# A change to a kernel

A Trainium2 kernel in raw Bass. Each change is traced through the code before it is run; then its result is given, and at the end why.

## The inputs

From the reference program:

~~~python
kernel_name = 'mk_decoder_postln_d1_seqx_r8_5a9664'
~~~

The reference program's inputs, by name, type and shape:

~~~text
x: float32 [64, 64, 128]
ctx_1024: float32 [64, 64, 128]
L0_attn_mask: bool [4, 256]
L0_attn_W_qk: float32 [128, 1024]
L0_attn_W_v: float32 [128, 128]
L0_attn_W_out: float32 [128, 128]
L0_attn_b_out: float32 [128]
L0_attn_conv: float32 [8, 21]
L0_xattn_w_igate: float32 [4, 384]
L0_xattn_b_igate: float32 [4]
L0_xattn_w_fgate: float32 [4, 384]
L0_xattn_b_fgate: float32 [4]
L0_xattn_ln_weight: float32 [128]
L0_ffn_shared_up: float32 [1, 128, 512]
L0_ffn_shared_down: float32 [1, 512, 128]
L0_ffn_routed_up: float32 [8, 128, 512]
L0_ffn_routed_down: float32 [8, 512, 128]
L0_ffn_router_w: float32 [128, 8]
~~~

## The kernel

This version passes the check below. Parts that the changes do not touch are left out, as marked.

~~~python
import concourse.bass as bass
from concourse import mybir
from contextlib import ExitStack
F32 = mybir.dt.float32
F32R = mybir.dt.float32r
BF16 = mybir.dt.bfloat16
I32 = mybir.dt.int32
ALU = mybir.AluOpType
ACT = mybir.ActivationFunctionType
AX = mybir.AxisListType
P = 128
B, S, D = 64, 64, 128
NT = B * S // P
GT = 4
NG = NT // GT
W = GT * P
H, DQ = 8, 64
# ... lines 18 to 20 left out
FF, E = 512, 8
# ... lines 22 to 28 left out
RT = 2 * GT
# ... lines 30 to 34 left out
        self.eng, self.sem, self.base, self.n = eng, sem, 0, 0
# ... lines 36 to 39 left out
    def start(self, base):
        self.base, self.n = base, 0
# ... lines 42 to 44 left out
def spread(ap, shape):
    return ap.unsqueeze(len(shape) - 1).broadcast_to(shape)
def decoder_layer(nc, x, ctx_in, w_qk, w_v, w_out, b_out, conv, w_ig, b_ig, w_fg, b_fg, ln_w,
                  sh_up, sh_down, ro_up, ro_down, router_w, out):
    es = ExitStack()
    def sb(name, shape, dt=F32):
# ... lines 51 to 57 stand in the diff
    conv_pad = nc.dram_tensor("conv_pad", (H, P), F32, kind="Internal").ap()
    slots = nc.dram_tensor("slots", (E * REG + SLOT_TILES * P, ROW), F32, kind="Internal").ap()
    routed = nc.dram_tensor("routed", (2 * B * S + DUMP * P, D), F32, kind="Internal").ap()
    tkr = sb("tkr", [P, NT, ROW])
    tok = tkr[:, :, 0:D]
    x2T = sb("x2T", [P, NT * P])
    wup = sb("wup", [P, E * FF])
    wdn = sb("wdn", [P, E * FC * D])
    sup = sb("sup", [P, FF])
    sdn = sb("sdn", [P, FC, D])
    ident = sb("ident", [P, P])
# ... lines 69 to 71 left out
    causal = sb("causal", [P, NH * S], BF16)
    eps = sb("eps", [P, 1])
# ... lines 74 to 81 stand in the diff
    cin = sb("cin", [H, 2 * MAXPOS + 1])
    bias = sb("bias", [P, H, S])
    gw = sb("gw", [2 * NH, 3 * D])
# ... lines 85 to 89 left out
    lnw = sb("lnw", [P, D])
    rw = sb("rw", [P, E])
# ... lines 92 to 102 stand in the diff
    rden = sb("rden", [P, GT, H])
    o = sb("o", [P, D])
    oT = sb("oT", [P, P])
    res = sb("res", [P, GT, D])
    stats = sb("stats", [P, GT, 6])
    mv = sb("mv", [P, GT, 2])
    lnv = sb("lnv", [P, GT])
# ... lines 110 to 116 stand in the diff
    vals = [sb(f"vals{n}", [P, GT, NH, DH + 1]) for n in range(2)]
    fpre = sb("fpre", [P, P])
# ... lines 119 to 125 left out
    keep_s = sb("keep_s", [P, 2, S])
    drop_s = sb("drop_s", [P, 2, S])
# ... lines 128 to 181 left out
    shT = [qblk[a][:, :, :, :].rearrange("p n h s -> p (n h s)").rearrange("p (c w) -> p c w", w=W) for a in range(2)]
    NX = 8
    xr = [zbuf[:, n * ROW:(n + 1) * ROW] for n in range(NX)]
    yr = [zbuf[:, NX * ROW + n * D:NX * ROW + (n + 1) * D] for n in range(4)]
    xrT = cT[0][:, 0:2 * P].rearrange("p (a d) -> p a d", a=2)
    wst = prob[:, 0:2, :]
# ... lines 188 to 195 stand in the diff
    rstd1_ok x2_ok bsteps x2T_ps lg_ps lg_ok lmax_ok lexp_ok tokb_ok lnd_ok fl_ps hlw_ok
    tk_ok x2e_ok shift_ok rsteps hotb_ok rank_ps rk_ok slot_ok cnt_ok toff_ok st_pad iota_ok
# ... lines 198 to 204 left out
    def g4(t):
        return bass.ds(t, GT)
# ... lines 207 to 217 left out
    block = es.enter_context(nc.Block())
    @block.sync
    def _(sp):
        def load_x(g):
            r = slice(g * GT, g * GT + GT)
            if g > 0:
# ... lines 224 to 231 stand in the diff
                         (bf[:, :], bass.AP(tensor=b_fg.tensor, offset=0, ap=[[0, P // NH], [1, NH], [1, 1]])),
                         (rw[:, :], router_w),
                         (lnw[:, :], bass.AP(tensor=ln_w.tensor, offset=0, ap=[[0, P], [1, D]]))):
# ... lines 235 to 238 left out
        sp.dma_start(hankel, bass.AP(tensor=conv_pad.tensor, offset=0, ap=[[1, S], [P, H], [1, S]])).then_inc(s["ld_hank"], 16)
        for g in range(1, NG):
            load_x(g)
        sp.wait_ge(s["pre_ok"], 1)
        for n in range(SLOT_TILES // DUMP):
            rows = slice(E * REG + n * DUMP * P, E * REG + (n + 1) * DUMP * P)
# ... lines 245 to 251 stand in the diff
            if g > 0:
                sp.wait_ge(s["cT_ps"], g)
            sp.dma_start(cs[:, :, :], ctx_tok[:, g * GT:g * GT + GT, :]).then_inc(s["cs_ok"], 16)
        def second_copy(g):
            r = slice(g * GT, g * GT + GT)
            sp.wait_ge(s["x2_ok"], GT * g + GT)
            if g > 0:
                sp.wait_ge(s["tk_ok"], 16 * g)
            sp.dma_start(tk1[:, r, 0:D], tok[:, r, :]).then_inc(s["tk_ok"], 16)
# ... lines 261 to 266 stand in the diff
                context(g + 5)
        sp.wait_ge(s["cnt_ok"], 1)
# ... lines 269 to 286 left out
        for g in range(NG):
# ... lines 288 to 290 left out
            for k, y in enumerate((y0, y1)):
                sp.dma_start(y[:, r, :], routed[k * B * S:(k + 1) * B * S, :].rearrange("(p t) d -> p t d", t=NT)[:, r, :])\
                    .then_inc(ld_y[g], 16)
        for g in range(NG):
            r = slice(g * GT, g * GT + GT)
# ... lines 296 to 299 left out
    @block.gpsimd
    def _(pool):
# ... lines 302 to 311 stand in the diff
        st(pool.tensor_copy(identb[:, :], ident[:, :]))
        st(pool.memset(flip[:, :], 0.0))
        st(pool.affine_select(out=flip[:, :].rearrange("p (a s) -> p a s", a=2), in_=flip[:, :].rearrange("p (a s) -> p a s", a=2),
                              compare_op=ALU.not_equal, fill=1.0, base=1 - S, pattern=[[0, 2], [1, S]], channel_multiplier=1))
        st(pool.memset(causal[:, :], 0.0))
        for a in range(2):
            v = causal[a * S:(a + 1) * S, :].rearrange("p (h s) -> p h s", h=NH)
            st(pool.affine_select(out=v, in_=v, compare_op=ALU.is_ge, fill=-BIG, base=0,
                                  pattern=[[0, NH], [1, S]], channel_multiplier=-1))
# ... lines 321 to 328 stand in the diff
            st(pool.affine_select(out=v, in_=v, compare_op=ALU.is_ge, fill=0.0, base=-h * DH, pattern=[[0, DH]], channel_multiplier=1))
            st(pool.affine_select(out=v, in_=v, compare_op=ALU.is_ge, fill=0.0, base=(h + 1) * DH - 1, pattern=[[0, DH]], channel_multiplier=-1))
        st(pool.tensor_tensor(cen[:, :], cen[:, :], ident[:, :], ALU.add))
        st(pool.iota(io_e[:, :], [[-1, E]], base=E, channel_multiplier=0, allow_small_or_imprecise_dtypes=True))
        st(pool.iota(io_128[:, :], [[P, NT]], base=0, channel_multiplier=0, allow_small_or_imprecise_dtypes=True))
        st(pool.iota(io_reg[:, :], [[REG, E]], base=0, channel_multiplier=0, allow_small_or_imprecise_dtypes=True))
# ... lines 335 to 358 stand in the diff
                pool.wait_ge(s["res1_ok"], g)
            pool.tensor_tensor(hlw[:, :, :].rearrange("p (k h) d -> p k (h d)", k=GT),
                               hst[g % 2][:, :, :].rearrange("p (k h) d -> p k (h d)", k=GT),
                               lnw[:, :].unsqueeze(1).broadcast_to([P, GT, D]), ALU.mult).then_inc(s["hlw_ok"], 1)
# ... lines 363 to 369 left out
        pool.wait_ge(s["s_ps"], NT)
        pool.iota(tk1[:, :, :].bitcast(I32)[:, :, DEST], [[1, NT]], base=B * S, channel_multiplier=NT).then_inc(s["iota_ok"], 1)
# ... lines 372 to 378 left out
        with pool.Fori(0, SLOT_TILES // NX) as i:
            for n in range(NX):
                pause(pool, s["y_ok"], NX * i + n + 1, s["passed_pool"])
                pool.indirect_dma_start(routed, bass.IndirectOffsetOnAxis(ap=xr[n][:, :].bitcast(I32)[:, DEST:DEST + 1], axis=0),
# ... lines 383 to 400 stand in the diff
        def pT_evac(g, k):
            act.wait_ge(s["pT_ps"], GT * g + k + 1)
# ... lines 403 to 409 stand in the diff
            act.wait_ge(ln_sem, count)
            act.activation(r_out, ln_out, ACT.Exp, scale=-0.5).then_inc(r_sem, 1)
        def v_evac(g, first):
            act.wait_ge(s["v_ps"], g + 1)
            if not first:
                act.wait_ge(s["av_ps"], GT * g)
            for half in range(2):
                r = slice(half * S, half * S + S)
                act.activation(vblk[r, :, half, 0:DV], bank[7][r, :].rearrange("p (n d) -> p n d", d=DV),
                               ACT.Copy).then_inc(s["v_ok"], 1)
        def turned_x(g):
            act.wait_ge(s["x1T_ps"], g + 1)
            act.activation(xTp[g % 2][:, :], x_bank(g)[:, :], ACT.Copy).then_inc(s["x1T_ok"], 1)
        def turned_ctx(g):
            act.wait_ge(s["cT_ps"], g + 1)
            act.activation(cT[g % 2][:, :], c_bank(g)[:, :], ACT.Copy).then_inc(s["cT_ok"], 1)
        def queries(g, h):
            r = slice(h * DH, (h + 1) * DH)
            act.activation(qblk[g % 2][r, :, h, :], x_bank(g)[r, :].rearrange("p (n s) -> p n s", s=S),
                           ACT.Copy).then_inc(s["qblk_ok"], 1)
        def values(g):
            act.wait_ge(s["vc_ps"], g + 1)
            act.activation(vals[g % 2][:, :, :, 0:DH], c_bank(g)[:, :].rearrange("p (k h d) -> p k h d", k=GT, h=NH),
                           ACT.Copy).then_inc(s["vals_ok"], 1)
        def gates(g):
            act.wait_ge(s["g_ps"], g + 1)
            act.activation(flog[:, :], bank[7][:, 0:P], ACT.Abs, bias=bf[:, 0:1]).then_inc(s["fabs_ok"], 1)
            act.activation(fpre[:, :], bank[7][:, 0:P], ACT.Identity, bias=bf[:, 0:1])
            act.wait_ge(s["fabs_ok"], g + 1)
            act.activation(flog[:, :], flog[:, :], ACT.Exp, scale=-1.0).then_inc(s["fexp_ok"], 1)
            act.wait_ge(s["fexp_ok"], g + 1)
            act.activation(flog[:, :], flog[:, :], ACT.Ln, bias=1.0).then_inc(s["flog_ok"], 1)
        def maxima(g):
            act.wait_ge(s["mrow_ok"], g + 1)
            act.activation(emx[:, :], mrow[:, :], ACT.Exp, scale=-1.0).then_inc(s["emx_ok"], 1)
# ... lines 445 to 521 stand in the diff
            act.wait_ge(s["x2T_ps"], g + 1)
            act.activation(x2T[:, g * W:(g + 1) * W], bank[2][:, :], ACT.Copy).then_inc(s["x2e_ok"], 1)
# ... lines 524 to 526 left out
        def floors(g):
            act.wait_ge(s["fl_ps"], g + 1)
            act.activation(floor[g % 2][:, :, :], bank[7][:, 2 * P:3 * P].rearrange("p (k r) -> p k r", k=GT)[:, :, 0:NH],
                           ACT.Copy).then_inc(s["floor_ok"], 1)
# ... lines 531 to 535 left out
        def heads_keep(g):
# ... lines 537 to 539 left out
            for j in range(2):
                act.activation(hst[g % 2][:, 8 * j:8 * j + 8, :], heads_of(j), ACT.Copy).then_inc(s["h_ok"], 1)
        def squares(g):
            for j in range(2):
                act.activation(hsq[:, 8 * j:8 * j + 8, :], heads_of(j), ACT.Square).then_inc(s["hsq_ok"], 1)
            act.activation(nsq[:, :], nrm[:, :, :].rearrange("p k h -> p (k h)"), ACT.Square, scale=LN_EPS ** 0.5,
                           bias=neps[:, 0:1]).then_inc(s["nsq_ok"], 1)
        def rsqrt_h(g):
# ... lines 548 to 550 left out
            act.activation(hrs[:, :], hln[:, :], ACT.Exp, scale=-0.5).then_inc(s["hrs_ok"], 1)
        def rsqrt_x(g):
            rsqrt(s["mv1_ok"], GT * g + GT, mv[:, :, 1], lnv[:, :], s["lnv1_ok"], rstd[:, :], s["rstd1_ok"], g + 1)
        def group_b(g):
            now, before, last = 0 <= g < NG, 0 <= g - 1 < NG, 0 <= g - 2 < NG
# ... lines 556 to 621 left out
        def last_rstd(g):
            r = slice(g * GT, g * GT + GT)
            act.wait_ge(s["mv2_ok"], GT * g + GT)
            act.activation(lnf[:, r], mvf[:, r, 1], ACT.Ln, bias=eps[:, 0:1]).then_inc(s["lnv2_ok"], 1)
            act.wait_ge(s["lnv2_ok"], g + 1)
            act.activation(rstdf[:, r], lnf[:, r], ACT.Exp, scale=-0.5).then_inc(s["rstd2_ok"], 1)
        def last_act(g):
            act.wait_ge(s["shift_ok"], min(g + 1, NG - 1))
            for t in range(g * GT, g * GT + A_TILES[g][0]):
                m = act.activation(fin[:, t, :], total(t), ACT.Identity, scale=rstdf[:, t:t + 1], bias=shift[:, t:t + 1])
# ... lines 632 to 637 left out
        last_act(NG - 1)
# ... lines 639 to 702 stand in the diff
        def prob_turn(g, k):
            pe.wait_ge(s["exp_ok"], GT * g + k + 1)
            pe.wait_ge(s["pT_ok"], GT * g + k + 1)
            for j in range(4):
                m = pe.transpose(bank[6][:, j * P:(j + 1) * P], prob[:, k, j * P:(j + 1) * P], ident[:, :])
# ... lines 708 to 776 stand in the diff
            pe.wait_ge(s["cs_ok"], 16 * (g + 1))
            for k in range(GT):
                m = pe.transpose(c_bank(g)[:, k * P:(k + 1) * P], cs[:, k, :], ident[:, :])
            m.then_inc(s["cT_ps"], 1)
        def turn_x(g):
            if g > 0:
                pe.wait_ge(s["qblk_ok"], NH * g)
            pe.wait_ge(s["x1_ok"], GT * g + GT)
            for k in range(GT):
                m = pe.transpose(x_bank(g)[:, k * P:(k + 1) * P], tok[:, g * GT + k, :], ident[:, :])
            m.then_inc(s["x1T_ps"], 1)
        def centred(g):
            for k in range(GT):
                m = mm(c_bank(g)[:, k * P:(k + 1) * P], cT[g % 2][:, k * P:(k + 1) * P], cen[:, :], start=True, stop=True)
            m.then_inc(s["vc_ps"], 1)
        def gates(g):
# ... lines 793 to 796 left out
            for ty in range(2):
                for n, src in enumerate((xTp[g % 2], cT[g % 2])):
                    for k in range(GT):
# ... lines 800 to 815 stand in the diff
        def qk(g, k):
# ... lines 817 to 861 left out
        def ranks(r):
# ... lines 863 to 866 left out
            mm(bank[2][:, RT * E:2 * RT * E], onesb[:, :], hb, start=True, stop=True).then_inc(s["rank_ps"], 1)
        def group_b(g):
            now, last = 0 <= g < NG, 0 <= g - 2 < NG
# ... lines 870 to 891 left out
            if last:
                router(g - 2)
            if second:
# ... lines 895 to 901 stand in the diff
        def sh_up_mm(g):
            for c in range(FC):
                if g >= 1:
                    pe.wait_ge(s["sh_ok"], FC * (g - 1) + c + 1)
                mm(bank[SH_BANK[c]][:, :], sup[:, c * P:(c + 1) * P], x2T[:, g * W:(g + 1) * W],
# ... lines 907 to 937 left out
        def turn(t, n, i):
# ... lines 939 to 941 left out
            pe.transpose(bank[n % 2][:, 0:P], xr[n % NX][:, 0:D], ident[:, :]).then_inc(s["xr_ps"], 1)
# ... lines 943 to 977 left out
        def sums(g):
# ... lines 979 to 981 left out
            mm(bank[FIN_BANK[g]][:, :], ident[:, :], y1[:, r, :], start=False, stop=True, skip_group_check=True).then_inc(s["tot_ps"], 1)
# ... lines 983 to 987 left out
        pe.wait_ge(s["ld_wup"], 16)
# ... lines 989 to 1001 left out
    def _(dve):
        tt, tsc, stt = dve.tensor_tensor, dve.tensor_scalar, dve.scalar_tensor_tensor
        dve.sem_inc(s["res_ok"], GT)
        dve.sem_inc(s["pT_ok"], 1)
        st = Steps(dve, s["vsteps"])
        dve.wait_ge(s["ld_conv"], 16)
        lo = S - 1 - MAXPOS
        nn = 2 * MAXPOS + 1
        dve.tensor_copy(cpad[:, lo:lo + nn], cin[:, :]).then_inc(s["cpad_ok"], 1)
        dve.tensor_copy(cpad[:, 0:lo], cin[:, 0:1].broadcast_to([H, lo])).then_inc(s["cpad_ok"], 1)
        dve.tensor_copy(cpad[:, lo + nn:P], cin[:, nn - 1:nn].broadcast_to([H, P - lo - nn])).then_inc(s["cpad_ok"], 1)
        st(dve.memset(eps[:, :], LN_EPS))
        st(dve.memset(onesb[:, :], 1.0))
        st(dve.memset(one8[:, :], 1.0))
# ... lines 1016 to 1025 stand in the diff
        st(dve.memset(keep_s[:, :, 0], 0.0))
        st(dve.memset(drop_s[:, :, :], 0.0))
        st(dve.memset(drop_s[:, :, 0], -BIG))
        st(dve.memset(neps[:, :], LN_EPS ** 0.5 * 1e-6))
        st(dve.memset(segm[:, :, :], 1.0))
# ... lines 1031 to 1037 stand in the diff
        dve.wait_ge(s["gwT_ps"], 1)
        st(dve.tensor_copy(gwT[:, :, :], bank[6][:, 0:24].rearrange("p (a b) -> p a b", a=3)))
        st(tt(gwT[:, 1, :], gwT[:, 1, :], gwT[:, 2, :], ALU.add))
        for n in range(2):
            for ty, cols in ((0, NH), (1, 0)):
                st(dve.tensor_copy(wg[n][:, ty, :].rearrange("p (j h) -> p j h", h=NH),
                                   gwT[:, n, cols:cols + NH].unsqueeze(1).broadcast_to([P, HR // NH, NH])))
        dve.wait_ge(s["const_p"], 3)
        st(dve.tensor_reduce(row[:, :], ident[:, :].rearrange("p (k r) -> p r k", k=GT)[:, 0:2 * NH, :], AX.X, ALU.add))
        st(dve.tensor_reduce(a_mul[:, :], row[:, 0:NH], AX.X, ALU.add))
        st(dve.tensor_reduce(a_add[:, :], row[:, NH:2 * NH], AX.X, ALU.add))
        st(tsc(a_add[:, :], a_add[:, :], -1.0, None, ALU.mult))
        dve.sem_inc(s["gw_ok"], 1)
        def layernorm(g, mv_sem, rstd_sem, src, dst, done):
            dve.wait_ge(rstd_sem, g + 1)
            for k in range(GT):
                tsc(dst[:, k, :], src[:, k, :], mv[:, k, 0:1], rstd[:, k:k + 1],
                    ALU.subtract, ALU.mult).then_inc(done, 1)
# ... lines 1056 to 1067 stand in the diff
        def residual(g, k):
# ... lines 1069 to 1081 stand in the diff
        ist = Steps(dve, s["igsteps"])
        I_STEPS = 4
        def front(g):
            ist.start(g * I_STEPS)
            dve.wait_ge(s["flog_ok"], g + 1)
            ist(stt(logf[:, :], fpre[:, :], 0.0, flog[:, :], ALU.min, ALU.subtract))
            ist(dve.tensor_tensor_scan(cumf[:, :], keep_s[:, :, :].rearrange("p a s -> p (a s)"), logf[:, :], 0.0,
                                       ALU.mult, ALU.add))
            ist(stt(arow[:, :], bank[7][:, P:2 * P], bi[:, 0:1], cumf[:, :], ALU.add, ALU.subtract))
            if g > 0:
                dve.wait_ge(s["rh_ok"], NH * g)
            ist(dve.tensor_tensor_scan(amax[:, :], drop_s[:, :, :].rearrange("p a s -> p (a s)"), arow[:, :], -BIG,
                                       ALU.add, ALU.max))
# ... lines 1095 to 1125 stand in the diff
        def score(g, k):
# ... lines 1127 to 1130 left out
            stt(cmat[:, k % 2, :], bank[3 + k % 2][:, 0:256], DH ** -0.5, decay[:, k % 2, :],
                ALU.mult, ALU.mult).then_inc(s["c_ok"], 1)
        def normaliser(g):
# ... lines 1134 to 1141 left out
            stt(nrm[:, :, :], floor[g % 2][:, :, :], 1e11, nrm[:, :, :], ALU.min, ALU.max).then_inc(s["nrm_ok"], 1)
# ... lines 1143 to 1147 left out
        def variance(g):
# ... lines 1149 to 1151 left out
            stt(hva[:, :], hva[:, :], 1.0 / DH, nsq[:, :], ALU.mult, ALU.add).then_inc(s["hva_ok"], 1)
        def residual_b(g):
            dve.wait_ge(s["hrs_ok"], g + 1)
            dve.wait_ge(s["hlw_ok"], g + 1)
            tt(hlw[:, :, :], hlw[:, :, :], spread(hrs[:, :], [P, GT * NH, DH]), ALU.mult).then_inc(s["hn_ok"], 1)
            dve.wait_ge(s["hn_ok"], g + 1)
            h3 = hlw[:, :, :].rearrange("p (k h) d -> p k (h d)", k=GT)
            tt(res[:, :, :], h3, tok[:, g4(g * GT), :], ALU.add).then_inc(s["res1_ok"], 1)
# ... lines 1160 to 1172 left out
        def route_logits(b):
            dve.wait_ge(s["lg_ok"], 2 * b + 2)
            r(dve.tensor_reduce(m8[:, :], lg[:, :, :], AX.X, ALU.max))
            tt(lg[:, :, :], lg[:, :, :], spread(m8[:, :], full), ALU.subtract).then_inc(s["lmax_ok"], 1)
        def route_choice(b):
# ... lines 1178 to 1191 left out
            tt(hotb[:, :, :], hot[:, 0, :, :], hot[:, 1, :, :], ALU.add).then_inc(s["hotb_ok"], 1)
# ... lines 1193 to 1208 left out
        def slot_table():
            dve.wait_ge(s["slot_ok"], NR)
            last = cume[0:1, :, RT]
            dve.tensor_copy(padi[:, :], last).then_inc(s["cnt_ok"], 1)
# ... lines 1213 to 1226 left out
        def base(g):
# ... lines 1228 to 1231 left out
            stt(tg, tg, 2.0, bank[4 + g % 2][:, :].rearrange("p (k d) -> p k d", k=GT),
                ALU.mult, ALU.add).then_inc(s["base_ok"], 1)
        def group_b(g):
            now, before, last, after = 0 <= g < NG, 0 <= g - 1 < NG, 0 <= g - 2 < NG, 0 <= g + 1 < NG
# ... lines 1236 to 1269 left out
        dve.wait_ge(s["const_p"], N_TABLES)
# ... lines 1271 to 1292 left out
        def w_out(t, n):
# ... lines 1294 to 1296 left out
            dve.tensor_copy(wst[:, n % 2, :], wup[:, bass.ds(e * FF, FF)]).then_inc(s["wst_ok"], 1)
        def y_out(t, n, times):
# ... lines 1299 to 1301 left out
            tsc(yr[n % 4][:, :], bank[6 + n % 2][:, 0:D], xr[n % NX][:, GATE:GATE + 1], None,
                ALU.mult).then_inc(s["y_ok"], 1)
# ... lines 1304 to 1310 left out
        dve.wait_ge(s["ld_wup"], 16)
# ... lines 1312 to 1334 left out
        def shifts(g):
            r = slice(g * GT, g * GT + GT)
            dve.wait_ge(s["rstd2_ok"], g + 1)
            stt(shift[:, r], mvf[:, r, 0], -1.0, rstdf[:, r], ALU.mult, ALU.mult).then_inc(s["shift_ok"], 1)
# ... lines 1339 to 1375 left out
~~~

## The check

Each version is built for the chip and then run in the instruction-level simulator with its race detector on. The run must end, and the outputs must be finite and agree with the reference within bounds. A version can fail by a data race, a semaphore race, a deadlock, NaN or inf, wrong values, a read of memory that it has not written, or a refusal by the build. The simulator fills memory that was never written with NaN and refuses most reads of bytes that still belong to an earlier tile. The race detector takes semaphore waits and drains, with what follows from them, as order. Queue order serves between TensorE's matmuls and transposes, except in the row-tile case below; on another engine it does not order a compute instruction's write after an earlier compute instruction's read, whatever the distance. It also counts as data races, when nothing orders them, two engines on one PSUM bank and 32-partition quadrant, reads included; two matmuls from different row tiles of one tiling mode into one bank and quadrant; and two Pool instructions in which different Q7 cores both read or both write the same 16 partitions, the cores being counted from each operand's start partition. A wait on an engine's compute instruction covers its earlier compute instructions. Most reads of SBUF or PSUM bytes last written under another tensor's name are refused, padding included.

## Change 1, to the kernel above

~~~diff
--- before.py
+++ after.py
@@ -51,7 +51,9 @@
         return es.enter_context(nc.sbuf_tensor(name, shape, dt))
     def sem(name):
         return es.enter_context(nc.semaphore(name))
-    bank = [es.enter_context(nc.psum_tensor(f"bank{n}", [P, 512], F32)) for n in range(8)]
+    pair = es.enter_context(nc.psum_tensor("pair", [P, 2, 512], F32))
+    bank = [pair[:, n, :] for n in range(2)]
+    bank += [es.enter_context(nc.psum_tensor(f"bank{n}", [P, 512], F32)) for n in range(2, 8)]
     x_tok = x.rearrange("(t a) s d -> (a s) t d", a=2)
     ctx_tok = ctx_in.rearrange("(t a) s d -> (a s) t d", a=2)
     out_tok = out.rearrange("(t a) s d -> (a s) t d", a=2)
@@ -74,8 +76,8 @@
     bout = sb("bout", [P, D])
     wv = sb("wv", [P, D])
     wo = sb("wo", [P, D])
-    pairw_hi = sb("pairw_hi", [P, H, D], F32R)
-    pairw_lo = sb("pairw_lo", [P, H, D], F32R)
+    wq_hi = sb("wq_hi", [P, H, D], F32R)
+    wq_lo = sb("wq_lo", [P, H, D], F32R)
     xT_hi = sb("xT_hi", [P, W], F32R)
     xT_lo = sb("xT_lo", [P, W], F32R)
     cpad = sb("cpad", [H, P])
@@ -92,11 +94,12 @@
     flip = sb("flip", [S, P])
     xT = sb("xT", [P, W])
     zbuf = sb("zbuf", [P, max(H * W, NT * ROW)])
-    z = zbuf[:, 0:H * W].rearrange("p (h w) -> p h w", h=H)
+    z = [a[:, 0:H * W].rearrange("p (h w) -> p h w", h=H) for a in (zbuf, wup)]
     tk1 = zbuf[:, 0:NT * ROW].rearrange("p (t r) -> p t r", r=ROW)
     prob = sb("prob", [P, GT, H * S])
     wqk = prob[:, 0:2, :].rearrange("p a b -> p (a b)")
-    wqkT = prob[:, 2:4, :].rearrange("p a (b c) -> p (a b) c", c=P)
+    wqk_cut = wqk.rearrange("p (w e c d) -> p w c e d", w=2, e=2, c=H // 2)
+    wq_cut = [w[:, :, :].rearrange("p (w c) (e d) -> p w c e d", w=2, e=2) for w in (wq_hi, wq_lo)]
     negmax = sb("negmax", [P, GT, H])
     probT = sb("probT", [P, GT * P])
     vblk = sb("vblk", [P, GT * 8, 2, DV + 1])
@@ -110,7 +113,7 @@
     rstd = sb("rstd", [P, GT])
     cs = sb("cs", [P, GT, D])
     x1T = sb("x1T", [P, W])
-    hankel = x1T[0:S, :].rearrange("p (h s) -> p h s", h=H)
+    hankel = probT[0:S, :].rearrange("p (h s) -> p h s", h=H)
     xTp = [xT, x1T]
     cT = [sb(f"cT{n}", [P, W]) for n in range(2)]
     qblk = [sb(f"qblk{n}", [P, 2 * GT, NH, S]) for n in range(2)]
@@ -188,8 +191,8 @@
     hT = prob[:, 2:4, :]
     y0, y1, fin = (a[:, :].rearrange("p (t d) -> p t d", d=D) for a in (wup, wdn, x2T))
     names = """ld_tok ld_wqk ld_conv ld_hank hank_ps bias_ok qzero_ok ld_attn ld_small ld_gw ld_wup ld_wdn ld_sh st_cpad cpad_ok
-    const_p const_v wqkT_ps wqkT_ok pw_ps pw_ok gwT_ps gw_ok vsteps xT_ps xT_ok xhi_ok xlo_ok
-    pwlo_ok z_ps z_ok s_ps v_ps v_ok logit_ok exp_ok pT_ps pT_ok av_ps o_ok oT_ps oT_ok pr_ps
+    const_p const_v wq_ok read_ok gwT_ps gw_ok vsteps xT_ps xT_ok xhi_ok xlo_ok
+    wqlo_ok z_ps z_ok s_ps v_ps v_ok logit_ok exp_ok pT_ps pT_ok av_ps o_ok oT_ps oT_ok pr_ps
     res_ok stat_ok mv_ok lnv_ok rstd_ok x1_ok asteps cs_ok x1T_ps x1T_ok cT_ps cT_ok g_ps
     vc_ps nrm_ok nsq_ok fabs_ok fexp_ok flog_ok igsteps al_ok rh_ok mrow_ok emx_ok floor_ok qblk_ok
     vals_ok dd_ps decay_ok c_ok u_ps h_ok hsq_ok hva_ok hn_ok hln_ok hrs_ok res1_ok mv1_ok lnv1_ok
@@ -224,8 +227,8 @@
                 sp.wait_ge(s["ld_tok"], 16 * g)
             sp.dma_start(tok[:, r, :], x_tok[:, r, :]).then_inc(s["ld_tok"], 16)
         sp.dma_start(cin[:, :], conv).then_inc(s["ld_conv"], 16)
+        load_x(0)
         sp.dma_start(wqk, w_qk).then_inc(s["ld_wqk"], 16)
-        load_x(0)
         sp.dma_start(gw[0:NH, :], w_ig).then_inc(s["ld_gw"], 16)
         sp.dma_start(gw[NH:2 * NH, :], w_fg).then_inc(s["ld_gw"], 16)
         for dst, src in ((bi[:, :], bass.AP(tensor=b_ig.tensor, offset=0, ap=[[0, P // NH], [1, NH], [1, 1]])),
@@ -245,7 +248,6 @@
             sp.dma_start(slots[rows, :].rearrange("(b p) r -> p b r", p=P), prefill[:, :, :]).then_inc(s["st_out"], 16)
         sp.dma_start(sup[:, :], sh_up[0]).then_inc(s["ld_sh"], 16)
         sp.dma_start(sdn[:, :, :], sh_down[0].rearrange("(c p) h -> p c h", p=P)).then_inc(s["ld_sh"], 16)
-        sp.dma_start(wup[:, :].rearrange("p (e f) -> p e f", e=E), ro_up.rearrange("e h f -> h e f")).then_inc(s["ld_wup"], 16)
         sp.dma_start(wdn[:, :].rearrange("p (e c h) -> p e c h", e=E, c=FC),
                      ro_down.rearrange("e (c p) h -> p e c h", p=P)).then_inc(s["ld_wdn"], 16)
         def context(g):
@@ -261,6 +263,7 @@
         for g in range(5):
             context(g)
         sp.wait_ge(s["iota_ok"], 1)
+        sp.dma_start(wup[:, :].rearrange("p (e f) -> p e f", e=E), ro_up.rearrange("e h f -> h e f")).then_inc(s["ld_wup"], 16)
         for g in range(NG):
             second_copy(g)
             if g + 5 < NG:
@@ -302,10 +305,15 @@
         st = Steps(pool, s["const_p"])
         def x_lo(g, q):
             pool.wait_ge(s["xhi_ok"], g + 1)
-            if not (isinstance(g, int) and g == 0):
-                pool.wait_ge(s["z_ps"], H * g)
+            pool.wait_ge(s["z_ps"], H * g)
             pool.wait_ge(s["xT_ok"], g + 1)
             pool.tensor_tensor(xT_lo[:, :], xTp[q][:, :], xT_hi[:, :], ALU.subtract).then_inc(s["xlo_ok"], 1)
+        def bias_in(g):
+            r = g4(g * GT) if not isinstance(g, int) else slice(g * GT, g * GT + GT)
+            pool.wait_ge(s["ld_attn"], 16 * 3)
+            pool.wait_ge(s["xT_ps"], g + 1)
+            pool.tensor_tensor(tok[:, r, :], tok[:, r, :], bout[:, :].unsqueeze(1).broadcast_to([P, GT, D]), ALU.add)\
+                .then_inc(s["tokb_ok"], 1)
         st(pool.memset(ident[:, :], 0.0))
         st(pool.affine_select(out=ident[:, :], in_=ident[:, :], compare_op=ALU.not_equal, fill=1.0,
                               base=0, pattern=[[-1, P]], channel_multiplier=1))
@@ -321,8 +329,6 @@
         st(pool.memset(trib[:, :], 1.0))
         st(pool.affine_select(out=trib[:, :], in_=trib[:, :], compare_op=ALU.is_gt, fill=0.0, base=0,
                               pattern=[[1, P]], channel_multiplier=-1))
-        x_lo(0, 0)
-        pool.wait_ge(s["xlo_ok"], 1)
         st(pool.memset(cen[:, :], -1.0 / DH))
         for h in range(NH):
             v = cen[:, h * DH:(h + 1) * DH]
@@ -335,24 +341,18 @@
         st(pool.iota(io_tau[:, :], [[1, SLOT_TILES]], base=0, channel_multiplier=0, allow_small_or_imprecise_dtypes=True))
         st(pool.iota(ext[:, :, 0], [[REG, E]], base=0, channel_multiplier=0, allow_small_or_imprecise_dtypes=True))
         st(pool.iota(tkr[:, :, :].bitcast(I32)[:, :, DEST], [[1, NT]], base=0, channel_multiplier=NT))
+        bias_in(0)
+        x_lo(1, 1)
+        bias_in(1)
         st(pool.memset(prefill[:, :, :], 0.0))
         pool.iota(prefill[:, :, :].bitcast(I32)[:, :, DEST], [[P, DUMP]], base=2 * B * S,
                   channel_multiplier=1).then_inc(s["pre_ok"], 1)
-        def bias_in(g):
-            r = g4(g * GT) if not isinstance(g, int) else slice(g * GT, g * GT + GT)
-            pool.wait_ge(s["xT_ps"], g + 1)
-            pool.tensor_tensor(tok[:, r, :], tok[:, r, :], bout[:, :].unsqueeze(1).broadcast_to([P, GT, D]), ALU.add)\
-                .then_inc(s["tokb_ok"], 1)
-        pool.wait_ge(s["ld_attn"], 16 * 3)
-        bias_in(0)
-        x_lo(1, 1)
-        bias_in(1)
         for q in range(2):
             pool.memset(qblk[q][:, :, :, :], 0.0).then_inc(s["qzero_ok"], 1)
         with pool.Fori(1, NG // 2) as i:
             for n in range(2):
+                bias_in(2 * i + n)
                 x_lo(2 * i + n, n)
-                bias_in(2 * i + n)
         def weighted(g):
             pool.wait_ge(s["h_ok"], 2 * g + 2)
             if g > 0:
@@ -383,18 +383,16 @@
                                         yr[n % 4][:, :], None).then_inc(sc_y[n % 4], 16)
     @block.scalar
     def _(act):
-        def x_hi(g):
+        def x_hi(g, q):
+            act.wait_ge(s["xT_ok"], g + 1)
+            act.wait_ge(s["z_ps"], H * g)
+            act.activation(xT_hi[:, :], xTp[q][:, :], ACT.Copy).then_inc(s["xhi_ok"], 1)
+        def x_evac(g, q):
             act.wait_ge(s["xT_ps"], g + 1)
-            if not (isinstance(g, int) and g == 0):
-                act.wait_ge(s["z_ps"], H * g)
-            act.activation(xT_hi[:, :], bank[7][:, :], ACT.Copy).then_inc(s["xhi_ok"], 1)
-        def x_evac(g, q):
             act.activation(xTp[q][:, :], bank[7][:, :], ACT.Copy).then_inc(s["xT_ok"], 1)
-        def z_evac(g, h):
+        def z_evac(g, h, q):
             act.wait_ge(s["z_ps"], H * g + h + 1)
-            if h == 0 and not (isinstance(g, int) and g == 0):
-                act.wait_ge(s["s_ps"], GT * g)
-            act.activation(z[:, h, :], bank[4 + h % 2][:, :], ACT.Copy).then_inc(s["z_ok"], 1)
+            act.activation(z[q][:, h, :], bank[4 + h % 2][:, :], ACT.Copy).then_inc(s["z_ok"], 1)
         def exps(g, k):
             act.wait_ge(s["logit_ok"], GT * g + k + 1)
             act.activation(prob[:, k, :], prob[:, k, :], ACT.Exp).then_inc(s["exp_ok"], 1)
@@ -403,7 +401,7 @@
             act.activation(probT[:, :], bank[6][:, :], ACT.Copy).then_inc(s["pT_ok"], 1)
         def oT_evac(g, k):
             act.wait_ge(s["oT_ps"], GT * g + k + 1)
-            act.activation(oT[:, :], bank[k][:, 136:136 + P], ACT.Copy).then_inc(s["oT_ok"], 1)
+            act.activation(oT[:, :], bank[2 + k % 2][:, 136:136 + P], ACT.Copy).then_inc(s["oT_ok"], 1)
         def rsqrt(mv_sem, need, src, ln_out, ln_sem, r_out, r_sem, count):
             act.wait_ge(mv_sem, need)
             act.activation(ln_out, src, ACT.Ln, bias=eps[:, 0:1]).then_inc(ln_sem, 1)
@@ -445,77 +443,83 @@
             for h in range(NH):
                 act.activation(rh[g % 2][:, :, h, :], amax[:, :].rearrange("p (a s) -> p a s", a=2), ACT.Identity,
                                scale=row[:, NH + h:NH + h + 1], bias=row[:, h:h + 1]).then_inc(s["rh_ok"], 1)
-        def group_a(g, q, more, first=False, front=False):
-            v_evac(g, first)
+        def group_a(g, q, more, turn=True, first=False, front=False):
+            if more:
+                x_hi(g + 1, 1 - q)
             if not first:
-                oT_evac(g - 1, GT - 1)
-            if more:
-                x_hi(g + 1)
-                x_evac(g + 1, 1 - q)
-            exps(g, 0)
-            if not first:
-                rsqrt_a(g - 1)
-            pT_evac(g, 0)
+                pT_evac(g - 1, 3)
+                oT_evac(g - 1, 2)
             if front:
                 turned_ctx(0)
                 turned_x(0)
+            exps(g, 0)
             if more:
-                z_evac(g + 1, 0)
+                z_evac(g + 1, 0, 1 - q)
+                z_evac(g + 1, 1, 1 - q)
+            v_evac(g, first)
+            pT_evac(g, 0)
+            if not first:
+                oT_evac(g - 1, 3)
             exps(g, 1)
-            if more:
-                z_evac(g + 1, 1)
-            pT_evac(g, 1)
-            if more:
-                z_evac(g + 1, 2)
-            oT_evac(g, 0)
             if front:
                 gates(0)
-            exps(g, 2)
             if more:
-                z_evac(g + 1, 3)
-            pT_evac(g, 2)
-            if more:
-                z_evac(g + 1, 4)
-            oT_evac(g, 1)
+                z_evac(g + 1, 2, 1 - q)
+                z_evac(g + 1, 3, 1 - q)
+            if not first:
+                rsqrt_a(g - 1)
+            pT_evac(g, 1)
+            oT_evac(g, 0)
             if front:
                 act.wait_ge(s["qzero_ok"], 2)
                 for h in range(NH):
                     queries(0, h)
+            exps(g, 2)
+            if more:
+                z_evac(g + 1, 4, 1 - q)
+                z_evac(g + 1, 5, 1 - q)
+            if turn:
+                x_evac(g + 2, q)
+            if front:
                 values(0)
+            pT_evac(g, 2)
+            oT_evac(g, 1)
             exps(g, 3)
             if more:
-                z_evac(g + 1, 5)
-            pT_evac(g, 3)
-            if more:
-                z_evac(g + 1, 6)
-            oT_evac(g, 2)
-            if more:
-                z_evac(g + 1, 7)
+                z_evac(g + 1, 6, 1 - q)
+                z_evac(g + 1, 7, 1 - q)
         def rsqrt_a(g):
             rsqrt(s["mv_ok"], GT * g + GT, mv[:, :, 1], lnv[:, :], s["lnv_ok"], rstd[:, :], s["rstd_ok"], g + 1)
         act.preload_act_table_set("natural_log_exp_and_others")
         act.dma_start(wv[:, :], w_v).then_inc(s["ld_attn"], 16)
         act.dma_start(wo[:, :], w_out).then_inc(s["ld_attn"], 16)
         act.dma_start(bout[:, :], bass.AP(tensor=b_out.tensor, offset=0, ap=[[0, P], [1, D]])).then_inc(s["ld_attn"], 16)
-        act.wait_ge(s["wqkT_ps"], 1)
-        act.activation(wqkT[:, 0:4, :], bank[0][:, :].rearrange("p (a b) -> p a b", a=4), ACT.Copy).then_inc(s["wqkT_ok"], 1)
-        act.activation(wqkT[:, 4:8, :], bank[1][:, :].rearrange("p (a b) -> p a b", a=4), ACT.Copy).then_inc(s["wqkT_ok"], 1)
-        x_hi(0)
+        act.wait_ge(s["xT_ps"], 1)
+        act.activation(xT_hi[:, :], bank[7][:, :], ACT.Copy).then_inc(s["xhi_ok"], 1)
+        act.wait_ge(s["ld_wqk"], 16)
+        for w in range(2):
+            for e in range(2):
+                act.activation(wq_cut[0][:, w, :, e, :], wqk_cut[:, w, :, e, :], ACT.Copy,
+                               scale=DQ ** -0.5 if w == 0 else 1.0).then_inc(s["wq_ok"], 1)
+        act.wait_ge(s["xlo_ok"], 1)
         x_evac(0, 0)
-        act.wait_ge(s["pw_ps"], 1)
-        for a in range(2):
-            act.activation(pairw_hi[:, a:H:2, :], bank[2 + a][:, :].rearrange("p (a b) -> p a b", a=4),
-                           ACT.Copy, scale=DQ ** -0.5).then_inc(s["pw_ok"], 1)
-        for h in range(H):
-            z_evac(0, h)
+        for h in range(2):
+            z_evac(0, h, 0)
+        x_evac(1, 1)
+        for h in range(2, H):
+            z_evac(0, h, 0)
         act.wait_ge(s["const_v"], 1)
-        group_a(0, 0, True, True)
-        with act.Fori(0, (NG - 2) // 2) as i:
+        group_a(0, 0, True, first=True)
+        with act.Fori(0, (NG - 4) // 2) as i:
             for n in range(2):
                 group_a(2 * i + 1 + n, 1 - n, True)
-        group_a(NG - 1, 1, False, front=True)
-        oT_evac(NG - 1, GT - 1)
+        group_a(NG - 3, 1, True)
+        group_a(NG - 2, 0, True, turn=False)
+        group_a(NG - 1, 1, False, turn=False, front=True)
+        pT_evac(NG - 1, 3)
+        oT_evac(NG - 1, 2)
         maxima(0)
+        oT_evac(NG - 1, 3)
         rsqrt_a(NG - 1)
         turned_ctx(1)
         def x2_keep(g):
@@ -639,64 +643,70 @@
     @block.tensor
     def _(pe):
         mm = pe.matmul
-        pe.wait_ge(s["const_p"], 3)
-        pe.wait_ge(s["ld_wqk"], 16)
-        for c in range(H):
-            m = pe.transpose(bank[c // 4][:, (c % 4) * P:(c % 4 + 1) * P], wqk[:, c * P:(c + 1) * P], ident[:, :])
-        m.then_inc(s["wqkT_ps"], 1)
+        def warm(n):
+            for _ in range(n):
+                mm(bank[6][:, 0:P], ident[:, :], ident[:, :], start=True, stop=True)
+        def x_turn(g):
+            pe.wait_ge(s["ld_tok"], 16 * (g + 1))
+            if g == 1:
+                pe.wait_ge(s["xT_ok"], 1)
+            if g >= 2:
+                pe.wait_ge(s["v_ok"], 2 * (g - 1))
+            for k in range(GT):
+                m = pe.transpose(bank[7][:, k * P:(k + 1) * P], tok[:, g * GT + k, :], ident[:, :])
+            m.then_inc(s["xT_ps"], 1)
+        def z_mm(g, h):
+            if h == 0:
+                pe.wait_ge(s["xlo_ok"], g + 1)
+            if g > 0 or h >= 2:
+                pe.wait_ge(s["z_ok"], H * g + h - 1)
+            mm(bank[4 + h % 2][:, :], wq_hi[:, h, :], xT_hi[:, :], start=True, stop=False)
+            mm(bank[4 + h % 2][:, :], wq_lo[:, h, :], xT_hi[:, :], start=False, stop=False)
+            mm(bank[4 + h % 2][:, :], wq_hi[:, h, :], xT_lo[:, :], start=False, stop=True).then_inc(s["z_ps"], 1)
+        pe.wait_ge(s["const_p"], 2)
+        warm(6)
+        x_turn(0)
+        warm(5)
+        for h in range(H):
+            if h % 4 == 0:
+                pe.wait_ge(s["wqlo_ok"], 2 + h // 2)
+            z_mm(0, h)
+            if h == 3:
+                x_turn(1)
+            if h == 5:
+                pe.wait_ge(s["const_p"], 5)
+                pe.wait_ge(s["ld_hank"], 16)
+                mm(bank[2][:, :], flip[:, :], hankel.rearrange("p h s -> p (h s)"), start=True, stop=True).then_inc(s["hank_ps"], 1)
         pe.wait_ge(s["ld_gw"], 32)
         for c in range(3):
             m = pe.transpose(bank[6][:, 8 * c:8 * c + 8], gw[:, c * D:(c + 1) * D], ident[0:8, 0:8])
         m.then_inc(s["gwT_ps"], 1)
-        def x_turn(g):
-            pe.wait_ge(s["ld_tok"], 16 * (g + 1))
-            if not (isinstance(g, int) and g == 0):
-                pe.wait_ge(s["v_ok"], 2 * g)
-            for k in range(GT):
-                m = pe.transpose(bank[7][:, k * P:(k + 1) * P], tok[:, g * GT + k, :], ident[:, :])
-            m.then_inc(s["xT_ps"], 1)
-        x_turn(0)
-        pe.wait_ge(s["wqkT_ok"], 2)
-        for a in range(2):
-            for j in range(4):
-                r = slice(a * DQ, (a + 1) * DQ)
-                m = mm(bank[2 + a][:, j * P:(j + 1) * P], wqkT[r, 4 + j, :], wqkT[r, j, :], start=True, stop=True)
-        m.then_inc(s["pw_ps"], 1)
-        pe.wait_ge(s["pwlo_ok"], 2)
-        pe.wait_ge(s["xlo_ok"], 1)
-        def z_mm(g, h, early=False):
-            if h == 0 and not (isinstance(g, int) and g == 0):
-                pe.wait_ge(s["xlo_ok"], g + 1)
-            if not (early and h < 2):
-                pe.wait_ge(s["z_ok"], H * g + h - 1)
-            mm(bank[4 + h % 2][:, :], pairw_hi[:, h, :], xT_hi[:, :], start=True, stop=False)
-            mm(bank[4 + h % 2][:, :], pairw_lo[:, h, :], xT_hi[:, :], start=False, stop=False)
-            mm(bank[4 + h % 2][:, :], pairw_hi[:, h, :], xT_lo[:, :], start=False, stop=True).then_inc(s["z_ps"], 1)
-        for h in range(H):
-            z_mm(0, h, True)
-            if h == 5:
-                pe.wait_ge(s["ld_hank"], 16)
-                mm(bank[1][:, :], flip[:, :], hankel.rearrange("p h s -> p (h s)"), start=True, stop=True).then_inc(s["hank_ps"], 1)
-        pe.wait_ge(s["ld_attn"], 16 * 3)
-        pe.wait_ge(s["const_v"], 1)
         def proj(g, k):
             pe.wait_ge(s["oT_ok"], GT * g + k + 1)
-            mm(bank[k][:, 264:264 + D], oT[:, :], wo[:, :], start=True, stop=True).then_inc(s["pr_ps"], 1)
+            mm(bank[2 + k % 2][:, 264:264 + D], oT[:, :], wo[:, :], start=True, stop=True).then_inc(s["pr_ps"], 1)
         def out_turn(g, k):
             pe.wait_ge(s["o_ok"], GT * g + k + 1)
-            pe.transpose(bank[k][:, 136:136 + P], o[:, :], ident[:, :]).then_inc(s["oT_ps"], 1)
-        def scores(g, q, k):
-            pe.wait_ge(s["res_ok"], GT * g + k + 1)
-            for a in range(2):
-                c = slice(k * P + a * S, k * P + a * S + S)
-                m = mm(bank[k][a * S:(a + 1) * S, :], xTp[q][:, c], z[:, :, c], start=True, stop=True)
+            pe.transpose(bank[2 + k % 2][:, 136:136 + P], o[:, :], ident[:, :]).then_inc(s["oT_ps"], 1)
+        def scores(g, k):
+            if k == 0:
+                pe.wait_ge(s["z_ok"], H * g + H)
+            if g > 0 or k > 0:
+                pe.wait_ge(s["read_ok"], GT * g + k)
+            zg = z[g % 2]
+            for c in range(H // 2):
+                for e in range(2):
+                    for a in range(2):
+                        r, t = slice(e * DQ, (e + 1) * DQ), slice(k * P + a * S, k * P + a * S + S)
+                        m = mm(bank[e][a * S:(a + 1) * S, c * S:(c + 1) * S], zg[r, c, t], zg[r, H // 2 + c, t],
+                               start=True, stop=True)
             m.then_inc(s["s_ps"], 1)
-        def values(g, q):
+        def values(g):
+            pe.wait_ge(s["xT_ok"], min(g + 2, NG))
             for k in range(GT):
                 for a in range(2):
                     for half in range(2):
                         m = mm(bank[7][half * S:(half + 1) * S, k * P + a * 64:k * P + a * 64 + 64],
-                               xTp[q][:, k * P + a * S:k * P + a * S + S],
+                               xTp[g % 2][:, k * P + a * S:k * P + a * S + S],
                                wv[:, :].rearrange("p (j e d) -> p e j d", e=2, d=DV)[:, half],
                                start=True, stop=True)
             m.then_inc(s["v_ps"], 1)
@@ -708,69 +718,66 @@
             m.then_inc(s["pT_ps"], 1)
         def heads(g, k):
             pe.wait_ge(s["pT_ok"], GT * g + k + 2)
+            pe.wait_ge(s["res_ok"], GT * g + k + 3)
             if k == 0:
                 pe.wait_ge(s["v_ok"], 2 * g + 2)
             for j in range(4):
                 for a in range(2):
-                    m = mm(bank[k][a * S:(a + 1) * S, j * 34:j * 34 + 34],
+                    m = mm(bank[2 + k % 2][a * S:(a + 1) * S, j * 34:j * 34 + 34],
                            probT[:, j * P + a * S:j * P + a * S + S],
                            vblk[:, k * 8 + a * 4 + j, :, :], start=True, stop=True)
             m.then_inc(s["av_ps"], 1)
-        def group_a(g, q, more, first=False):
-            pe.wait_ge(s["z_ok"], H * g + H)
-            if g == 0:
-                pe.wait_ge(s["bias_ok"], 1)
-            scores(g, q, 0)
+        def group_a(g):
+            more, first, last = g + 1 < NG, g == 0, g == NG - 1
+            scores(g, 0)
             if not first:
-                out_turn(g - 1, GT - 1)
-            if more:
-                x_turn(g + 1)
-            scores(g, q, 1)
-            if not first:
-                proj(g - 1, GT - 1)
-            scores(g, q, 2)
-            scores(g, q, 3)
-            if g == NG - 1:
+                prob_turn(g - 1, 3)
+                out_turn(g - 1, 2)
+            values(g)
+            if last:
                 pe.wait_ge(s["const_p"], N_CONST)
                 pe.wait_ge(s["gw_ok"], 1)
                 turn_ctx(0)
                 turn_x(0)
-            prob_turn(g, 0)
             if more:
                 z_mm(g + 1, 0)
-            heads(g, 0)
-            if more:
                 z_mm(g + 1, 1)
-            prob_turn(g, 1)
+            if not first:
+                heads(g - 1, 3)
+                proj(g - 1, 2)
+            scores(g, 1)
+            prob_turn(g, 0)
+            if not first:
+                out_turn(g - 1, 3)
             if more:
                 z_mm(g + 1, 2)
-            if g == NG - 1:
+                z_mm(g + 1, 3)
+            if last:
+                pe.wait_ge(s["v_ok"], 2 * NG)
                 gates(0)
+            heads(g, 0)
+            if not first:
+                proj(g - 1, 3)
+            scores(g, 2)
+            prob_turn(g, 1)
             out_turn(g, 0)
-            heads(g, 1)
-            if more:
-                z_mm(g + 1, 3)
-            if g == NG - 1:
-                centred(0)
-            proj(g, 0)
-            prob_turn(g, 2)
             if more:
                 z_mm(g + 1, 4)
+                z_mm(g + 1, 5)
+            if g + 2 < NG:
+                x_turn(g + 2)
+            if last:
+                centred(0)
+            heads(g, 1)
+            proj(g, 0)
+            scores(g, 3)
+            prob_turn(g, 2)
             out_turn(g, 1)
-            heads(g, 2)
-            if more:
-                z_mm(g + 1, 5)
-            proj(g, 1)
-            prob_turn(g, 3)
             if more:
                 z_mm(g + 1, 6)
-            out_turn(g, 2)
-            heads(g, 3)
-            if more:
                 z_mm(g + 1, 7)
-            proj(g, 2)
-            if more:
-                values(g + 1, 1 - q)
+            heads(g, 2)
+            proj(g, 1)
         def turn_ctx(g):
             if g > 0:
                 pe.wait_ge(s["vals_ok"], g)
@@ -800,16 +807,20 @@
                         m = mm(bank[7][k * HR:(k + 1) * HR, ty * P:(ty + 1) * P], wg[n][:, ty, :], src[:, k * P:(k + 1) * P],
                                start=(n == 0), stop=(n == 1), skip_group_check=True)
             m.then_inc(s["g_ps"], 1)
-        pe.wait_ge(s["xT_ok"], 1)
-        values(0, 0)
-        group_a(0, 0, True, True)
-        for g in range(1, NG - 1):
-            group_a(g, g % 2, True)
-        group_a(NG - 1, 1, False)
-        out_turn(NG - 1, GT - 1)
-        pe.wait_ge(s["res_ok"], GT + NT - 2)
+        pe.wait_ge(s["ld_attn"], 16 * 3)
+        pe.wait_ge(s["const_v"], 1)
+        pe.wait_ge(s["bias_ok"], 1)
+        for g in range(NG):
+            group_a(g)
+        prob_turn(NG - 1, 3)
+        out_turn(NG - 1, 2)
+        pe.wait_ge(s["read_ok"], NT)
         turn_ctx(1)
-        proj(NG - 1, GT - 1)
+        heads(NG - 1, 3)
+        proj(NG - 1, 2)
+        out_turn(NG - 1, 3)
+        turn_x(1)
+        proj(NG - 1, 3)
         def floors(g):
             pause(pe, s["emx_ok"], g + 1, s["passed_pe"])
             pe.transpose(bank[7][:, 2 * P:3 * P], emx[:, :], ident[:, :]).then_inc(s["fl_ps"], 1)
@@ -895,7 +906,6 @@
                 turn_x(g + 2)
             if now:
                 av(g, 3)
-        turn_x(1)
         pe.wait_ge(s["res_ok"], NT + GT)
         for g in range(NG):
             group_b(g)
@@ -1016,10 +1026,13 @@
         st(dve.memset(vblk[:, :, :, :], 0.0))
         st(dve.memset(vblk[0:S, :, 0, DV:DV + 1], 1.0))
         st(dve.memset(vblk[S:P, :, 1, DV:DV + 1], 1.0))
-        for a in range(2):
-            dve.wait_ge(s["pw_ok"], a + 1)
-            stt(pairw_lo[:, a:H:2, :], bank[2 + a][:, :].rearrange("p (a b) -> p a b", a=4), DQ ** -0.5,
-                pairw_hi[:, a:H:2, :], ALU.mult, ALU.subtract).then_inc(s["pwlo_ok"], 1)
+        dve.wait_ge(s["xhi_ok"], 1)
+        tt(xT_lo[:, :], bank[7][:, :], xT_hi[:, :], ALU.subtract).then_inc(s["xlo_ok"], 1)
+        for w in range(2):
+            for e in range(2):
+                dve.wait_ge(s["wq_ok"], 2 * w + e + 1)
+                stt(wq_cut[1][:, w, :, e, :], wqk_cut[:, w, :, e, :], DQ ** -0.5 if w == 0 else 1.0, wq_cut[0][:, w, :, e, :],
+                    ALU.mult, ALU.subtract).then_inc(s["wqlo_ok"], 1)
         for q in range(2):
             st(dve.memset(vals[q][:, :, :, DH:DH + 1], 1.0))
         st(dve.memset(keep_s[:, :, :], 1.0))
@@ -1031,7 +1044,7 @@
         st(dve.memset(segm[:, :, 0], 0.0))
         dve.sem_inc(s["const_v"], 1)
         dve.wait_ge(s["hank_ps"], 1)
-        dve.tensor_copy(bias[:, :, :].rearrange("p h s -> p (h s)"), bank[1][:, :]).then_inc(s["bias_ok"], 1)
+        dve.tensor_copy(bias[:, :, :].rearrange("p h s -> p (h s)"), bank[2][:, :]).then_inc(s["bias_ok"], 1)
         dve.wait_ge(s["bias_ok"], 1)
         dve.wait_ge(s["ld_small"], 16 * 4)
         st(tsc(lnw[:, :], lnw[:, :], 1.0, None, ALU.add))
@@ -1056,12 +1069,14 @@
         def scores(g, k, st):
             dve.wait_ge(s["s_ps"], GT * g + k + 1)
             p3 = prob[:, k, :].rearrange("p (h j) -> p h j", h=H)
-            st(tt(prob[:, k, :], bank[k][:, :], bias[:, :, :].rearrange("p h j -> p (h j)"), ALU.add))
+            tt(prob[:, k, :].rearrange("p (e x) -> p e x", e=2), pair[:, :, 0:256],
+               bias[:, :, :].rearrange("p (e c) j -> p e (c j)", e=2), ALU.add).then_inc(s["read_ok"], 1)
+            dve.wait_ge(s["read_ok"], GT * g + k + 1)
             st(dve.tensor_reduce(negmax[:, k, :], p3, AX.X, ALU.max))
             tt(p3, p3, spread(negmax[:, k, :], [P, H, S]), ALU.subtract).then_inc(s["logit_ok"], 1)
         def head_out(g, k, st):
             dve.wait_ge(s["av_ps"], GT * g + k + 1)
-            u = bank[k][:, 0:136].rearrange("p (h d) -> p h d", h=H)
+            u = bank[2 + k % 2][:, 0:136].rearrange("p (h d) -> p h d", h=H)
             st(dve.reciprocal(rden[:, k, :], u[:, :, DV]))
             tt(o[:, :].rearrange("p (h d) -> p h d", h=H), u[:, :, 0:DV],
                spread(rden[:, k, :], [P, H, DV]), ALU.mult).then_inc(s["o_ok"], 1)
@@ -1069,13 +1084,13 @@
             dve.wait_ge(s["pr_ps"], GT * g + k + 1)
             if k == 0:
                 dve.wait_ge(s["tokb_ok"], g + 1)
-            tt(res[:, k, :], bank[k][:, 264:264 + D], tok[:, g * GT + k, :], ALU.add).then_inc(s["res_ok"], 1)
+            tt(res[:, k, :], bank[2 + k % 2][:, 264:264 + D], tok[:, g * GT + k, :], ALU.add).then_inc(s["res_ok"], 1)
             dve.wait_ge(s["res_ok"], GT * g + k + 1 + GT)
             dve.bn_stats(stats[:, k, :], res[:, k, :]).then_inc(s["stat_ok"], 1)
             pause(dve, s["stat_ok"], GT * g + k + 1, s["passed_dve"])
             dve.bn_aggr(mv[:, k, :], stats[:, k, :]).then_inc(s["mv_ok"], 1)
         ast = Steps(dve, s["asteps"])
-        A_STEPS = 3 * GT
+        A_STEPS = 2 * GT
         def x1_out(g):
             layernorm(g, s["mv_ok"], s["rstd_ok"], res, tok[:, g4(g * GT), :], s["x1_ok"])
             dve.wait_ge(s["x1_ok"], GT * g + GT)
@@ -1095,31 +1110,37 @@
             tt(mrow[:, :], cumf[:, :], amax[:, :], ALU.add).then_inc(s["mrow_ok"], 1)
             tsc(al[g % 2][:, :], arow[:, :], a_mul[:, 0:1], a_add[:, 0:1], ALU.mult, ALU.add).then_inc(s["al_ok"], 1)
             assert ist.n == I_STEPS
-        def group_a(g, first, more=True, last=False):
-            ast.start(g * A_STEPS)
+        def group_a(g, first=False, last=False):
+            ast.start(0 if first else g * A_STEPS - 2)
+            if not first:
+                head_out(g - 1, 2, ast)
             scores(g, 0, ast)
             if not first:
-                residual(g - 1, GT - 1)
+                residual(g - 1, 2)
+                head_out(g - 1, 3, ast)
             scores(g, 1, ast)
+            if not first:
+                residual(g - 1, 3)
+            head_out(g, 0, ast)
             scores(g, 2, ast)
-            head_out(g, 0, ast)
             if not first:
                 x1_out(g - 1)
+            residual(g, 0)
             head_out(g, 1, ast)
             scores(g, 3, ast)
-            residual(g, 0)
-            head_out(g, 2, ast)
-            residual(g, 1)
             if last:
                 front(0)
-            head_out(g, 3, ast)
-            residual(g, 2)
-            assert ast.n == A_STEPS
-        group_a(0, True)
+            residual(g, 1)
+            assert ast.n == A_STEPS - (2 if first else 0)
+        group_a(0, first=True)
         with dve.Fori(1, NG - 1) as g:
-            group_a(g, False)
-        group_a(NG - 1, False, False, True)
-        residual(NG - 1, GT - 1)
+            group_a(g)
+        group_a(NG - 1, last=True)
+        ast.start(NG * A_STEPS - 2)
+        head_out(NG - 1, 2, ast)
+        residual(NG - 1, 2)
+        head_out(NG - 1, 3, ast)
+        residual(NG - 1, 3)
         x1_out(NG - 1)
         dve.wait_ge(s["const_p"], N_CONST)
         bst = Steps(dve, s["bsteps"])
~~~

### Trace

1. Hunks in order.
- Banks 0 and 1 become `pair`; banks 2..7 keep their names.
- `pairw_*` becomes `wq_*`; `z` becomes two buffers, `zbuf` and `wup`; `wq_cut` and `wqk_cut` are views.
- `hankel` moves from `x1T` to `probT`.
- Semaphores: `wq_ok`, `read_ok`, `wqlo_ok` replace five others.
- SP: `load_x(0)` comes earlier; the `wup` load moves behind `iota_ok`.
- Pool: `x_lo(0, 0)` leaves; `bias_in` moves.
- ACT: `x_hi` reads `xTp`, `z_evac` takes a buffer, group order changes, Fori is shorter.
- PE: start-up rewritten, `scores` has K=64, heads/out/proj alternate on banks 2 and 3, group order and tail change.
- DVE: first `xT_lo`, `wq_lo`, bias from bank 2, two-bank `scores`, `A_STEPS = 2 * GT`, new order.

2. Does the new algebra give the old logits? `wqk` columns are (w e c d), so head = 4e+c. `wq_cut` puts them at index 4w+c, column 64e+d. `z[4w+c]` rows 64e.. then hold q or k of head 4e+c. `scores` contracts `zg[r, c, t]` (queries) with `zg[r, H // 2 + c, t]` (keys), into bank e, columns 64c. The read pairs `pair[:, :, 0:256]` with bias "(e c) j", the same head order. The scale falls on w == 0 in both hi and lo. All 128 partitions and 256 columns of each bank are written before the read. Values agree.

3. Do the K=64 row tiles share a bank? The row tile is e and the bank is e, so bank 0 sees only rows 0..63 and bank 1 only rows 64..127. The PSUM page of the Trainium skill flags different row tiles in one bank and quadrant; that does not arise. DVE reads both banks in one instruction with one PSUM input, and PE waits `read_ok` 4g+k before the next scores.

4. Start-up. PE waits `const_p` 2 (ident memset, select), warms bank 6, then transposes x(0) to bank 7. ACT writes `xT_hi` from it; DVE waits `xhi_ok` 1 and writes `xT_lo`; ACT waits `xlo_ok` 1 before `x_evac(0, 0)`. So ACT and DVE never read bank 7 together. `x_turn(1)` waits `xT_ok` 1. Could Pool's increments of `xlo_ok` satisfy the wait for 1? Pool's first needs `z_ps` 8, which follows PE's own wait on 1, and `xhi_ok` 2, which follows ACT's. Ordered.

5. `wq_lo`: DVE waits `wq_ok` 1..4; PE waits `wqlo_ok` 2 at h=0 and 4 at h=4. q halves (w=0) are indices 0..3, so 2 suffices. `wqk` lives in `prob[:, 0:2]`; DVE overwrites it only after `s_ps`, behind these waits.

6. Start-up deadlock? ACT evacuates z 0 and 1, then waits `xT_ps` 2. PE's h=3 needs `z_ok` 2, available; `x_turn(1)` follows; h=4 needs `z_ok` 3, given after `x_evac(1, 1)`. No cycle. Hankel needs `const_p` 5: ident 2, identb 3, flip 4 and 5. Matches. `probT` is first overwritten after `pT_ps`, later on PE than the hankel read. Bank 2 is reused by heads only after `bias_ok`.

7. `z` in `wup`: is the weight load late enough? SP waits `iota_ok`, and Pool raises it after `s_ps` NT = 32, which covers scores(7,3), the last reader. Size: E·FF = 4096 = H·W. z_evac(g+1) overwrites the buffer of g-1; its `z_ps` wait covers PE's earlier scores(g-1). The removed `s_ps` wait is not needed. Zbuf's `tk1` iota has the same `s_ps` wait.

8. Middle group, g=3. PE: S0, prob_turn(2,3), out_turn(2,2), values(3), z0 z1, heads(2,3), proj(2,2), S1, prob_turn(3,0), out_turn(2,3), z2 z3, heads(3,0), proj(2,3), S2 and so on.
ACT: x_hi(4), pT(2,3), oT(2,2), exp0, z0 z1, v_evac needing `av_ps` 12 from heads(2,3), which needs `pT_ok` 13 (given) and residual(2,1) (done). Then pT(3,0), oT(2,3), exp1, z2 z3, rsqrt_a(2) after residual(2,3).
DVE: head_out(2,2), S0, residual(2,2), head_out(2,3), S1, residual(2,3) needing proj(2,3), which needs heads(3,0) and oT(2,3); neither needs DVE beyond residual(2,2). Then x1_out(2), residual(3,0), head_out(3,1), S3. heads(3,2) needs residual(3,0), which needs proj(3,0), issued earlier. No cycle.

9. Banks 2/3: for index m, heads waits `res_ok` m+3. With GT preset, residual j leaves j+5, so residual m-2 is done, the last reader of that bank. m=0,1 pass on the preset 4. out_turn waits `o_ok`, proj waits `oT_ok`: one engine on the bank at a time.

10. Single buffers. `oT`: out_turn and proj alternate on PE, so each evacuation follows the earlier proj. `probT`: prob_turn(k) follows heads(k-1). `o`: a residual (through `pr_ps`) stands before every next head_out. `prob[:, 3]`: scores(g,3) follows prob_turn(g-1,3).

11. Bank 7 and `xTp`. values(g) waits `xT_ok` g+2, so x(g+1) is out of bank 7; x_turn(g+2) waits `v_ok` 2(g+1). x_evac(g+2) overwrites `xTp[g%2]` after `xT_ps`, behind values(g) and z_mm(g), which waited for Pool's read. x_hi reads ACT's own write behind `xT_ok`. Counts: turns 0..5 evacuate x(2)..x(7); Fori runs groups 1..4, then 5, 6, 7.

12. Steps: group 0 does 4 scores + 2 heads = 6 = 8-2; later groups 8, base 8g-2; tail base 62. Asserts hold.

13. Last group and tail. gates(0) overwrites bank 7 after `v_ok` 16. ACT gates precede front(0); maxima(0) precedes oT(7,3), and front needs no later PE work. turn_ctx(1) now waits `read_ok` 32. The definitions of `c_bank` and `x_bank` are left out. The old turn_ctx(1) waited for residual(7,1) only, consistent with banks 0 or 1 for group 1, both clear by `read_ok`. turn_x(1) follows.

14. Pool. bias_in(g) waits `xT_ps`, so the transpose has read tok; residual waits `tokb_ok`. bias_in(2) needs x_turn(2) in group 0, before any need for x_lo(2). `pre_ok` needs x_lo(1,1), which needs only groups 0 and 1 data; SP issues all load_x before waiting on it.

15. Forecast: no fault found. The riskiest access is ACT's writes of z into `wup` against the weight load, closed by `sp.wait_ge(s["iota_ok"], 1)` behind `pool.wait_ge(s["s_ps"], NT)`. What remains uncertain is the left-out bank map at the tail.

Verdict before the run: it passes the check (chance of passing: 84 in 100).

### Result

The version passed the check.

## Why change 1 passed

A near version failed with a data race:

~~~text
RaceCondition: Single-core race (core 0)
READ(flip) without proper synchronization with prior op WRITE(flip) which is Pool instruction #10, but this READ is only synchronized with Pool instructions through #7.
Prior Instruction I-608 :  PL TensorScalarAffineSelect out=[dt.float32@flip_set:[[128, 64], [1, 128]]] in=[R[Pool_val_1065353216_609], dt.float32@flip_set:[[128, 64], [1, 128]]] base=-63 pattern=[[0, 2], [1, 64]] channel_multiplier=1 compare_op=AluOpType.not_equal fill_value=nan  update:S[const_p]++1
[cut]
~~~

From that version to this one:

~~~diff
--- before.py
+++ after.py
@@ -675,4 +675,5 @@
                 x_turn(1)
             if h == 5:
+                pe.wait_ge(s["const_p"], 5)
                 pe.wait_ge(s["ld_hank"], 16)
                 mm(bank[2][:, :], flip[:, :], hankel.rearrange("p h s -> p (h s)"), start=True, stop=True).then_inc(s["hank_ps"], 1)
~~~

The easiest place to break was the new start-up read of `flip`. The old PE code waited `pe.wait_ge(s["xlo_ok"], 1)` before the z matmuls. Pool's `x_lo(0, 0)` gave that increment and stood after both `flip` writes. By the check's rule that a wait on an engine's compute instruction covers its earlier compute instructions, it covered `flip`.

Change 1 removes `x_lo(0, 0)`, and DVE's `xT_lo` subtract now gives the first `xlo_ok`. PE's first wait falls from `const_p` 3 to 2, which covers `ident` only. The printed waits of PE, ACT and DVE up to the hankel matmul carry nothing later from Pool.

`pe.wait_ge(s["const_p"], 5)` closes this. Pool's steps are `ident` memset 1, `ident` select 2, `identb` copy 3, `flip` memset 4 and `flip` select 5.

The near version lacks only that line. Its message names the `flip` `affine_select` as the prior write (I-608, `base=-63`, `update:S[const_p]++1`). The reader is known to be ordered only through Pool #7. The part of the message shown names no reading instruction. It is likely the matmul on `flip[:, :]` and `hankel`, the only PE read of `flip` printed. The deciding rule, an unordered read after a write, comes from the message.

On a chip. No chip run of this version is shown, and a pass in the simulator leaves that open.

The trace in hindsight. The forecast was right. Step 6 decided it: "Hankel needs `const_p` 5: ident 2, identb 3, flip 4 and 5. Matches." It did not note that the old cover came through Pool's `xlo_ok`, and step 15 ranked the `wup` load as riskier.

Step 8 is false in "neither needs DVE beyond residual(2,2)". oT(2,3) needs out_turn(2,3), which waits `o_ok` 12 from head_out(2,3), the DVE item after residual(2,2). It still precedes residual(2,3), so no cycle arises. The step's DVE list also leaves out head_out(3,0) and S2, which stand between residual(2,3) and x1_out(2).

Step 13's bank guess rested on left-out lines: `c_bank` and `x_bank` are not printed. The pass settles that doubt for the simulator, and likewise the tail order and the `wup` reuse.

To carry over. When a change moves a semaphore's first increment from one engine to another, recount which earlier writes of the old engine, here Pool's `flip` steps, were ordered only through that wait.
